# Conditioned RMS-norm gated feed-forward with 8-bit activation codes and ternary weights

A Trainium2 kernel in Tile, and a series of changes to it. Each change is traced through the code, then its result is given.

For each batch the kernel forms gate and value blocks on the PE array, either directly (`plain`) or as seven half-size products per block (`Slot`), from operands split into high and low float16 planes. Hidden values go into `H`, a ring of `NSLOT` = 18 slots, and are scaled per token to integer codes that are stored as bfloat16 in `q_view(b)`, a view of the half `b % 2` of `R` that earlier holds that batch's token planes. While batch b computes, the `Filler` lists issue the last pair's maxima, the scaling and the copies of batch b - 1, and `Pair` runs its down projection against ternary weights in `wd`. After the last batch, `half_steps` gives a list `work` of scale and copy steps, which `do` issues by index between the remaining `Pair` stages of the batch before. Under `tc.manual_schedule()` the code sets the order of issue, and tracked dependences between reads and writes order the engines.

## The inputs

The reference program's inputs, by name, type and shape:

~~~text
x: float32 [4, 1024, 512]
cond_256: float32 [4, 128]
L0_cond_norm_w: float32 [512, 128]
L0_cond_up_w: float32 [4096, 512]
L0_cond_down_w: float32 [512, 2048]
~~~

## The kernel

This version passes the check below. Parts that the changes do not touch are left out, as marked.

~~~python
from contextlib import ExitStack
from itertools import islice, zip_longest
import concourse.bass as bass
import concourse.tile as tile
from concourse import bass_isa, mybir
from concourse.masks import make_identity
from concourse._compat import with_exitstack
F32 = mybir.dt.float32
F16 = mybir.dt.float16
BF16 = mybir.dt.bfloat16
F8 = mybir.dt.float8e4
I32 = mybir.dt.int32
AF = mybir.ActivationFunctionType
ALU = mybir.AluOpType
AX = mybir.AxisListType
PSUM = bass.MemoryType.PSUM
P = 128
EXPONENT = 0x7F800000
MAGIC = 1.5 * 2.0**23
EPS = 1e-6
W_UP = 2.0**12
X_UP = 2.0**8
C_ALL = 7
PLACE = {4: 0, 5: 1, 6: 2, 2: 3, 3: 4, 0: 5, 1: 6}
Y_FROM, Y_TO = 3, 5
W_AT = {
    "B11": (0, 0), "B12": (0, 1), "B21": (1, 0), "B22": (1, 1),
    "T1": (2, 0), "T3": (2, 1), "T2": (3, 0), "T4": (3, 1),
}
@with_exitstack
def glu_quant_kernel(
    ctx: ExitStack,
    tc: tile.TileContext,
    x: bass.AP,
# ... lines 35 to 39 left out
):
    nc = tc.nc
    PE, ACT, DVE, POOL, SP = nc.tensor, nc.scalar, nc.vector, nc.gpsimd, nc.sync
    B, S, D = x.shape
    C = cond.shape[1]
    FF = down_w.shape[1]
    TOK = 512
    HALF = D // 2
    NA = TOK // P
    NK = D // P
    NJ = FF // P
    xf = x.flatten_outer_dims()
    of = out.flatten_outer_dims()
    xv = xf.rearrange("(b h a r) d -> b a r h d", b=B, h=2, a=NA)
    cpool = ctx.enter_context(tc.tile_pool(name="const", bufs=1))
    sm = ctx.enter_context(tc.tile_pool(name="small", bufs=2))
    wpool = ctx.enter_context(tc.tile_pool(name="work", bufs=2))
    psum = ctx.enter_context(tc.tile_pool(name="psum", bufs=2, space=PSUM))
    ident = cpool.tile([P, P], F32, name="ident")
    neghalf = cpool.tile([P, 4], F32, name="neghalf")
    DVE.memset(neghalf, -0.5)
    undo = cpool.tile([P, 8], F32, name="undo")
    undo_up = undo[:, :2]
    DVE.memset(undo_up, 1.0 / W_UP)
    emask = undo[:, 2:4].bitcast(I32)
    DVE.memset(emask, EXPONENT)
    w_pow = undo[:, 4:8].rearrange("p (t c) -> p t c", t=2)
    DVE.memset(w_pow[:, :, 1], 0.5 * 2.0**-100 / W_UP)
    unmagic = cpool.tile([P, 1], F32, name="unmagic")
    DVE.memset(unmagic, -MAGIC)
    one = cpool.tile([P, 1], F32, name="one")
    DVE.memset(one, 1.0)
    ones = one.to_broadcast([P, P])
    R = cpool.tile([P, 2, NA * 2048], F32, name="R")
    M_AT = NA * C_ALL * HALF
    NSLOT = NJ + 2
    H = cpool.tile([P, NSLOT, 2, TOK], F32, name="H")
    wd = cpool.tile([P, 2, 4, NJ // 2, P], BF16, name="wd")
    wd8 = wd.bitcast(F8).rearrange("p c k j (o y) -> p c k j o y", y=2)
    SXY = cpool.tile([P, 2, 7, 2, HALF], F16, name="SXY")
# ... lines 80 to 82 left out
    for n in (1, 2, 4, 8, 16):
        DVE.tensor_scalar(col[:, n : 2 * n], col[:, :n], float(n), None, ALU.add)
    DVE.transpose(row, col)
    DVE.memset(ident, 0.0)
# ... lines 87 to 93 left out
    def t_view(b):
        v = R[:, b % 2].bitcast(F16)[:, : NA * C_ALL * 2 * HALF]
        return v.rearrange("p (a c l k t) -> p a c l k t", a=NA, c=C_ALL, l=2, k=2)
    def q_view(b):
        v = R[:, b % 2].bitcast(BF16)
        return v.rearrange("p (a h j t) -> p a h j t", a=NA, h=2, j=NJ)
    def m_view(b, h):
        return R[:, b % 2, M_AT + TOK * h : M_AT + TOK * (h + 1)]
    XP = R[:, 0, 0:4096].bitcast(F16)
    XP = XP.rearrange("p (l k t) -> p l k t", l=2, k=NK)
# ... lines 104 to 107 left out
    FAST = NJ - 11
    T0 = wd.bitcast(F16).rearrange("p a b c d -> p (a b c d)")
    T0 = T0.rearrange("p (c l k t) -> p c l k t", c=4, l=2, k=2)
    KEPT = 3
    TURNED = range(NJ - KEPT, NJ)
    LATER = [NJ - 2, NJ - 1, NJ - 3, *range(NJ - KEPT)]
    def block(g):
        return g if g < NJ else LATER[g % NJ]
    def s_tile(g):
        if NJ <= g < NJ + KEPT:
            return s_tile(block(g))
        if g >= NJ:
            return SXY[:, (g + 1) % 2]
        return S_more if g % 3 == 2 else SXY[:, g % 3]
    def h_slots(g, n=1):
        s = g % NSLOT
        return H[:, s : s + n]
    def pow2_floor(t):
        ti = t.bitcast(I32)
        m = emask[: t.shape[0], : t.shape[-1]]
        DVE.tensor_tensor(ti, ti, m, ALU.bitwise_and)
    def bank(tag, bufs, shape=None, name=None):
        return psum.tile(shape or [P, TOK], F32, name=name or tag, tag=tag, bufs=bufs)
    def po_bank(name, shape=None):
        return bank("po", 3, shape, name)
    scT = cpool.tile([P, NK, B], F32, name="scT")
    dx = cpool.tile([P, B], F32, name="dx")
    ux = cpool.tile([P, B], F32, name="ux")
# ... lines 136 to 141 left out
    def cond_turn():
# ... lines 143 to 148 left out
        ACT.copy(nwT, pt)
    def cond_scale_rest(ps, ks):
        n = B - 1
        for k in ks:
# ... lines 153 to 156 left out
    def cond_first_row():
        pc = bank("B", 1, name="pc")
        PE.matmul(pc[:, :C], ones[:1, :], cn[:1], start=True, stop=True)
        return pc
# ... lines 161 to 165 left out
    def cond_largest(b0, b1):
# ... lines 167 to 169 left out
        mx = sm.tile([P, B], F32, name=f"mx_{b0}", tag="mx")[:, : b1 - b0]
# ... lines 171 to 174 left out
    def cond_over(mx, b0, b1, tag):
        pm = bank(tag, {"po": 3}.get(tag, 2), [B, P], f"pm_{b0}")[: b1 - b0]
        PE.transpose(pm, mx, ident)
        return pm
    def cond_range_steps(pm, b0, b1):
        n = b1 - b0
        dg = sm.tile([B, B], F32, name=f"dg_{b0}", tag="dg")[:n, :n]
        yield dg
        d4 = sm.tile([B, 1], F32, name=f"d4_{b0}", tag="d4")[:n]
# ... lines 184 to 190 left out
    def cond_range(pm, b0, b1):
        steps = cond_range_steps(pm, b0, b1)
        dg = next(steps)
        in_turn(steps)
        return dg
# ... lines 196 to 205 left out
    def cond_rows():
        pr = po_bank("pr", [NK * B, P])
        PE.transpose(pr, scT.rearrange("p k b -> p (k b)"), ident)
        return pr
    def cond_rows_copy(pr):
        rows = sm.tile([NK * B, P], F32, name="rows", bufs=1)
        DVE.tensor_copy(rows, pr)
        return rows
    def cond_load_scale(b):
        sc = wpool.tile([P, D], F32, name=f"sc_{b}", tag="sc", bufs=1)
# ... lines 216 to 220 left out
    def cond_bring(b, sc):
        DVE.tensor_scalar(sc, sc, ux[:, b : b + 1], None, ALU.mult)
    sw = cpool.tile([P, NJ, 2], F32, name="sw")
    sg0 = sm.tile([P, NJ, 2], F32, name="sg_0", tag="sg")
    up_v = up_w.rearrange("(t j p) d -> j p t d", t=2, p=P)
    W_SLOT = {1: 12, 2: 13, 0: 14}
    W_EARLY = {3: 11, 4: 6, 5: 7, 6: 9, 7: 10, 8: 11}
    ROW_SLOT = {2: 16, 3: 8, 4: 15, 5: 16}
    iv = {}
    pw = {}
    W_HERE = {9: 3584, 10: 4608, 11: 5632, 12: 7168}
    def wn(j):
        if j in W_HERE:
            return R[:, 1, W_HERE[j] : W_HERE[j] + 2 * D].rearrange("p (t d) -> p t d", t=2)
        return H[:, W_EARLY.get(j, W_SLOT[j % 3])]
# ... lines 236 to 242 left out
    BY_SUM = 3
    def row_place(j):
        return H[:, ROW_SLOT.get(j, 15 + j % 2)]
    def w_largest(j, t0=0, t1=2):
        t = slice(t0, t1)
        am = sm.tile([P, 2], F32, name=f"wam_{j}_{t0}", tag="wam")[:, t]
# ... lines 249 to 257 left out
    def w_factor_steps(j, am, t0=0, t1=2):
# ... lines 259 to 268 left out
        if j not in iv:
            iv[j] = sm.tile([P, 2], F32, name=f"iv_{j}", tag="iv", bufs=3)
        DVE.reciprocal(iv[j][:, t], sw[:, j, t])
    def in_turn(*steps):
        for _ in zip_longest(*steps):
            pass
    def w_factor(j, am, t0=0, t1=2):
        in_turn(w_factor_steps(j, am, t0, t1))
    def w_range(j, t0=0, t1=2):
        w_factor(j, w_largest(j, t0, t1), t0, t1)
# ... lines 279 to 284 left out
    ROWS = 2
    LATE = 6
# ... lines 287 to 303 left out
    def a_parts(j):
        s = s_tile(j)
        return s[:, 5:7], s[:, 3] if j >= ROWS else A21[:, j % 3], s[:, 4]
    def w_split(j):
        c = slice(int(j >= FAST), 4)
        n = row_place(j).bitcast(F16).rearrange("p t (n w f) -> p (t n) w f", n=2, w=2)
        return n[:, c], wn(j).rearrange("p t (n f) -> p (t n) f", n=2)[:, c]
    def w_rows_high(j):
        n, f = w_split(j)
        ACT.copy(n[:, :, 0], f)
    def w_rows_low(j):
        n, f = w_split(j)
        DVE.tensor_tensor(n[:, :, 1], f, n[:, :, 0], ALU.subtract)
# ... lines 317 to 330 left out
    def w_low(j, ts=(1, 0)):
        gate, a21, a22 = a_parts(j)
        g, v = (p.rearrange("p (n f) -> p n f", n=2) for p in pw[j])
        if 1 in ts:
            DVE.tensor_tensor(gate[:, :, 1], g, gate[:, :, 0], ALU.subtract)
        if 0 in ts:
            DVE.tensor_tensor(a21[:, 1], v[:, 0], a21[:, 0], ALU.subtract)
            DVE.tensor_tensor(a22[:, 1], v[:, 1], a22[:, 0], ALU.subtract)
    def s_sum(j, n, eng=POOL):
        v = wn(j).rearrange("p t (n f) -> p t n f", n=2)
        a11, a12, a21, a22 = v[:, 1, 0], v[:, 1, 1], v[:, 0, 0], v[:, 0, 1]
        o, m, l, op = (
            (0, a21, a22, ALU.add), (2, a11, a21, ALU.subtract),
            (1, sf[:, 0], a11, ALU.subtract), (3, a12, sf[:, 1], ALU.subtract),
        )[n]
        eng.tensor_tensor(sf[:, o], m, l, op)
    s_rows = {}
    def s_parts(j):
        if j >= FAST:
            if j not in s_rows:
                s_rows[j] = [
                    wpool.tile([P, 2, 2, HALF], F16, name=f"s_rows_{j}_{n}", tag="xr") for n in range(2)
# ... lines 353 to 357 left out
    def s_high(j, n):
        s, f = s_parts(j)[n]
        ACT.copy(s[:, :, 0], f)
    def s_low(j, n, eng=POOL):
        s, f = s_parts(j)[n]
        eng.tensor_tensor(s[:, :, 1], f, s[:, :, 0], ALU.subtract)
    def s_spill(j, n):
        s = s_tile(j)
# ... lines 366 to 377 left out
    def s_turn(j, n):
        SP.dma_start_transpose(
            s_tile(j)[:, 2 * n : 2 * n + 2].rearrange("p c w (k f) -> p (c w k) f", k=2),
            s_rows[j][n].rearrange("p c w f -> p (c w f)"),
        )
    def s_load(g, c0, c1, turn=False):
        s, d = s_tile(g)[:, c0:c1], s_dram[block(g), :, c0 * 2 * HALF : c1 * 2 * HALF]
        if turn and block(g) not in TURNED:
            SP.dma_start_transpose(s.rearrange("p c w (k f) -> p (c w k) f", k=2), d)
        else:
            SP.dma_start(out=s.rearrange("p c w f -> p (c w f)"), in_=d)
    LOADS = ((Y_TO, C_ALL), (0, Y_FROM, True), (Y_FROM + 1, Y_TO), (Y_FROM, Y_FROM + 1, True))
    def s_load_x(g):
        s_load(g, *LOADS[0])
        s_load(g, *LOADS[1])
    def s_load_y(g):
        s_load(g, *LOADS[2])
        s_load(g, *LOADS[3])
    wmean = cpool.tile([P, 1], F32, name="wmean")
    wsc = cpool.tile([P, 1], F32, name="wsc")
    wsum = cpool.tile([P, 2 * NK], F32, name="wsum")
    HF = FF // 2
    ND = 2 * NK
    D_HERE = 6
    dn = {}
    tn = {}
    def d_part(n):
        if n in (6, 7) and n not in dn:
            return R[:, 1, (n - 6) * HF : (n - 5) * HF]
        return dn[n]
    def d_at(n):
        return n // 4 + 2 * (n % 2), n // 2 % 2, n % 2
    def d_load(n):
        c, u, _ = d_at(n)
        SP.dma_start(out=d_part(n), in_=down_w[c * P : (c + 1) * P, u * HF : (u + 1) * HF])
    def d_sum(n):
        jk = wpool.tile([P, HF], BF16, name=f"djk_{n}", tag="gm" if n >= D_HERE else "sc", bufs=1)
        ACT.activation(jk, d_part(n), AF.Abs, accum_out=wsum[:, n : n + 1])
    def d_total():
        DVE.tensor_reduce(wmean, wsum, AX.X, ALU.add)
        POOL.partition_all_reduce(wmean, wmean, P, bass_isa.ReduceOp.add)
    def d_mean():
        DVE.tensor_scalar(wmean, wmean, 1.0 / (D * FF), 1e-5, ALU.mult, ALU.max)
        DVE.reciprocal(wsc, wmean)
    D_WD = {3: 2, 4: 1, 5: 3}
    def d_fetch(n):
# ... lines 424 to 426 left out
        else:
            tag = {0: "xn", 1: "xt", 2: "nx", 6: "xn", 7: "nx"}[n]
            dn[n] = wpool.tile([P, HF], F32, name=f"dn_{n}", tag=tag, bufs=1)
        d_load(n)
    def d_round(n):
        ACT.activation(dn[n], dn[n], AF.Copy, scale=wsc, bias=MAGIC)
    def d_sign(n):
        y = n % 2
        if y == 0:
            tn[n // 2] = wpool.tile([P, HF], BF16, name=f"tn_{n}", tag="xr")
        t8 = tn[n // 2].bitcast(F8).rearrange("p (f y) -> p f y", y=2)
        ACT.activation(t8[:, :, y], dn[n], AF.Sign, bias=unmagic, saturate=False)
    def d_turn(m):
        SP.dma_start_transpose(wd[:, m // 2, m % 2], tn[m])
    def w_block(name):
        k, y = W_AT[name]
        return wd8[:, :, k, :, :, y]
    D_SUMS = [("T1", "B12", "B11"), ("T2", "B22", "T1"), ("T3", "B22", "B12"), ("T4", "B21", "T2")]
    def d_sums(ns):
        for n, c in [(n, c) for n in ns for c in range(2)]:
            o, m, l = (w_block(name) for name in D_SUMS[n])
            DVE.tensor_tensor(o[:, c], m[:, c], l[:, c], ALU.subtract, saturate=False)
    def rsqrt(ssq, rs, eng=POOL):
        eng.tensor_scalar(ssq, ssq, 1.0 / D, EPS, ALU.mult, ALU.add)
        POOL.tensor_tensor(rs, ssq, neghalf[:, : rs.shape[-1]], ALU.pow)
    class Tokens:
        def __init__(self, b, a, at=None, nx_at=None):
            self.b, self.a = b, a
            if at is None:
                if b == 1 and a % 2:
                    v = wpool.tile([P, 2 * TOK], F32, name=f"xa_{b}_{a}", tag="am", bufs=1)
                    self.xn = v.rearrange("p (h d) -> p h d", h=2)
                else:
                    self.xn = wpool.tile([P, 2, D], F32, name=f"xn_{b}_{a}", tag="xn", bufs=1)
                self.xt = wpool.tile([P, 4, HALF], F32, name=f"xt_{b}_{a}", tag="xt", bufs=1)
# ... lines 462 to 467 left out
        def load(self):
            SP.dma_start(out=self.xn, in_=xv[self.b, self.a])
        def square(self, h):
            b, a = self.b, self.a
            if self.ssq is None:
                self.ssq = sm.tile([P, 2], F32, name=f"ssq_{b}_{a}", tag="ssq")
# ... lines 474 to 477 left out
        def root(self):
            self.rs = sm.tile([P, 2], F32, name=f"rs_{self.b}_{self.a}", tag="rs")
            rsqrt(self.ssq, self.rs)
        def norm(self):
            self.square(0)
            self.square(1)
            self.root()
        def scale(self, sc, h):
            xn, r = self.xn[:, h], self.rs[:, h : h + 1]
            if self.b == 1:
                DVE.scalar_tensor_tensor(xn, xn, r, sc, ALU.mult, ALU.mult)
            else:
                ACT.activation(xn, xn, AF.Copy, scale=r)
                POOL.tensor_tensor(xn, xn, sc, ALU.mult)
        def sum(self, n, eng=POOL):
            xn, xt = self.xn, self.xt
            b11, b21 = xn[:, 0, :HALF], xn[:, 0, HALF:]
            b12, b22 = xn[:, 1, :HALF], xn[:, 1, HALF:]
            o, m, l, op = (
                (3, b22, b12, ALU.subtract), (1, b12, b11, ALU.subtract),
                (2, xt[:, 3], b11, ALU.add), (0, b21, xt[:, 2], ALU.subtract),
            )[n]
            eng.tensor_tensor(xt[:, o], m, l, op)
# ... lines 501 to 512 left out
        def place(self):
            if self.nx_at is None and self.b == 1 and self.a:
                self.nx = toks[0].nx
            elif self.nx_at is None:
                self.nx = wpool.tile(
                    [P, C_ALL, 2, HALF], F16, name=f"nx_{self.b}_{self.a}", tag="nx", bufs=1
                )
            else:
                v = h_slots(self.nx_at, 2).bitcast(F16).rearrange("p s h t -> p (s h t)")
                self.nx = v[:, : C_ALL * 2 * HALF].rearrange(
                    "p (c l d) -> p c l d", c=C_ALL, l=2
                )
        def high(self, part=None):
# ... lines 526 to 529 left out
        def low(self, eng, part=None):
            for n, f in self.parts()[slice(part, None if part is None else part + 1)]:
                eng.tensor_tensor(n[:, :, 1], f, n[:, :, 0], ALU.subtract)
        def turn(self, part=None):
            c = slice(0, C_ALL) if part is None else (slice(0, 2), slice(2, 3), slice(3, 7))[part]
            SP.dma_start_transpose(
                t_view(self.b)[:, self.a, c].rearrange("p c l k t -> p (c l k) t"),
                self.nx[:, c].rearrange("p c l d -> p (c l d)"),
            )
    TERMS = [(w, 1 - w, k) for w in (1, 0) for k in range(2)] + [(0, 0, k) for k in range(2)]
    FIRST = {0: (0, 0), 1: (2, 0), 2: (2, 1)}
    def operand(b, c, l, k):
        if b:
            return t_view(b)[:, :, c, l, k, :]
        if c in FIRST:
            k0, h = FIRST[c]
            v = XP[:, l, k0 + k, h * TOK : (h + 1) * TOK]
        else:
            v = T0[:, c - 3, l, k]
        return v.rearrange("p (a t) -> p a t", t=P)
    def product(c, g, ps, start, stop):
        s = s_tile(g)[:, PLACE[c]]
        s = s.rearrange("p w (k f) -> p w k f", k=2)
        o = ps.rearrange("p (a t) -> p a t", t=P)
        for n, (w, l, k) in enumerate(TERMS):
            PE.matmul(
                o, s[:, w, k, :], operand(g // NJ, c, l, k),
                start=start and n == 0, stop=stop and n == len(TERMS) - 1,
                skip_group_check=True,
            )
    def plain(j, t, h, ps):
        gate, a21, a22 = a_parts(j)
        a = [gate[:, 0], gate[:, 1]] if t else [a21, a22]
# ... lines 563 to 566 left out
        for n, (w, l, k) in enumerate(terms):
            PE.matmul(
                ps, a[k // 2][:, w, k % 2, :], XP[:, l, k, h * TOK : (h + 1) * TOK],
                start=n == 0, stop=n == len(terms) - 1,
            )
    TMP = [H[:, 5], H[:, 9], H[:, 4], H[:, 10]]
    def t0_whole(m, k0, h, eng=DVE):
        v = XP[:, :, k0 : k0 + 2, h * TOK : (h + 1) * TOK]
        eng.tensor_tensor(TMP[m], v[:, 0], v[:, 1], ALU.add)
    def t0_sum(o, m, l, op, eng=DVE):
        eng.tensor_tensor(TMP[o], TMP[m], TMP[l], op)
    def t0_high(o, c):
        ACT.copy(T0[:, c, 0], TMP[o])
    def t0_low(o, c, eng=DVE):
        eng.tensor_tensor(T0[:, c, 1], TMP[o], T0[:, c, 0], ALU.subtract)
    sg = {0: sg0}
    def gains(b):
        sg[b] = sm.tile([P, NJ, 2], F32, name=f"sg_{b}", tag="sg")
        DVE.tensor_scalar(sg[b], sw, dx[:, b : b + 1], None, ALU.mult)
    def gain(g, t):
        return sg[g // NJ][:, block(g), t : t + 1]
    def h_half(g, h):
        if g >= NJ and g % NJ in (2, 3):
            g ^= 1
        return h_slots(g)[:, 0, h]
    def nothing():
        pass
    WHOLE = 4
    halves = {}
    def half_gate(j, h):
        tag = ("po", 3) if j == WHOLE else ("A", 2) if h or j == 1 else ("B", 1)
        halves[j, h] = [bank(*tag, name=f"pg_{j}_{h}")]
        plain(j, 1, h, halves[j, h][0])
    def half_gelu(j, h):
        t1 = wpool.tile([P, TOK], F32, name=f"g_{j}_{h}", tag="t1")
        ACT.activation(t1, halves[j, h][0], AF.Gelu, scale=gain(j, 1))
        halves[j, h].append(t1)
    def half_value(j, h):
        tag = ("po", 3) if j == WHOLE and not h else ("E", 2)
        halves[j, h].append(bank(*tag, name=f"pv_{j}_{h}"))
        plain(j, 0, h, halves[j, h][-1])
    def half_out(j, h):
        _, t1, pv = halves.pop((j, h))
        DVE.scalar_tensor_tensor(h_half(j, h), pv, gain(j, 0), t1, ALU.mult, ALU.mult)
    def plain_first(between):
        ps = {1: bank("B", 1, name="pg_0_0"), 0: bank("A", 2, name="pv_0_0")}
        gate, a21, a22 = a_parts(0)
        order = [(1, w, 0, k) for w in range(2) for k in range(2)]
# ... lines 615 to 626 left out
        t1 = wpool.tile([P, TOK], F32, name="g_0_0", tag="t1")
# ... lines 628 to 630 left out
    class Slot:
        def __init__(self, g):
            self.g = g
        def first(self):
            self.A = bank("A", 2, name=f"A_{self.g}")
            product(0, self.g, self.A, True, True)
        def first_copy(self):
            self.B = bank("B", 1, name=f"B_{self.g}")
            ACT.copy(self.B, self.A)
        def fourth(self):
            self.E = bank("E", 2, name=f"E_{self.g}")
            product(4, self.g, self.E, True, True)
        def fourth_copy(self):
            self.v = wpool.tile([P, TOK], F32, name=f"v_{self.g}", tag="v")
            ACT.copy(self.v, self.E)
        def fifth(self):
            product(5, self.g, self.A, False, True)
        def fifth_copy(self):
            self.t2 = wpool.tile([P, TOK], F32, name=f"t2_{self.g}", tag="t2")
            ACT.copy(self.t2, self.A)
        def second(self):
            product(1, self.g, self.B, False, True)
        def second_gelu(self):
            self.t1 = wpool.tile([P, TOK], F32, name=f"t1_{self.g}", tag="t1")
            ACT.activation(self.t1, self.B, AF.Gelu, scale=gain(self.g, 1))
        def third(self):
            product(3, self.g, self.A, False, True)
        def third_out(self):
            DVE.scalar_tensor_tensor(
                h_half(self.g, 0), self.A, gain(self.g, 0), self.t1, ALU.mult, ALU.mult
            )
        def gate(self):
            product(2, self.g, self.E, False, True)
        def gate_sum(self):
            DVE.tensor_tensor(self.t2, self.E, self.t2, ALU.add)
        def gate_gelu(self):
            ACT.activation(self.t2, self.t2, AF.Gelu, scale=gain(self.g, 1))
        def value(self):
            product(6, self.g, self.A, False, True)
        def value_sum(self):
            DVE.tensor_tensor(self.v, self.A, self.v, ALU.add)
        def value_out(self):
            DVE.scalar_tensor_tensor(
                h_half(self.g, 1), self.v, gain(self.g, 0), self.t2, ALU.mult, ALU.mult
            )
# ... lines 676 to 708 left out
    def pair_max(b, i, h):
        v = h_slots(b * NJ + 2 * i, 2)[:, :, h].rearrange("p j t -> p t j")
        m = m_view(b, h)
        if i == 0:
            return [lambda: DVE.tensor_reduce(m, v, AX.X, ALU.max, apply_absolute_value=True)]
        gm = []
        def largest():
            gm.append(wpool.tile([P, TOK], F32, name=f"gm_{b}_{i}_{h}", tag="gm", bufs=1))
            DVE.tensor_reduce(gm[0], v, AX.X, ALU.max, apply_absolute_value=True)
        return [largest, lambda: DVE.tensor_tensor(m, m, gm[0], ALU.max)]
    ready = sm.tile([P, 1], F32, name="ready", bufs=1)
    DVE.memset(ready, 0.0)
    def get_ready():
        POOL.partition_all_reduce(ready, ready, P, bass_isa.ReduceOp.max)
    def am_tile(b):
        return wpool.tile([P, 2 * TOK], F32, name=f"am_{b}", tag="am", bufs=1)
    def token_max(b, h, am):
        c = slice(h * TOK, (h + 1) * TOK)
        POOL.partition_all_reduce(am[:, c], m_view(b, h), P, bass_isa.ReduceOp.max)
    def token_scale(h, am):
        c = slice(h * TOK, (h + 1) * TOK)
        yield 0.5, lambda: DVE.tensor_scalar(
            am[:, c], am[:, c], 1e-5, 1.0 / 127.0, ALU.max, ALU.mult
        )
        def part(n):
            c = slice(n * P, (n + 1) * P)
            return lambda: DVE.reciprocal(am[:, c], am[:, c])
        for n in range(h * NA, (h + 1) * NA):
            yield 0.9, part(n)
    FOLD = 16
    def token_row(h, am):
        few = sm.tile([P, TOK // FOLD], F32, name=f"few_{h}", tag="few")[:FOLD]
        v = am[0:1, h * TOK : (h + 1) * TOK]
        SP.dma_start(out=few, in_=v.rearrange("o (p n) -> o p n", p=FOLD))
        return few
    def token_fold(h, few):
        row = wpool.tile([P, TOK], F32, name=f"row_{h}", tag="gm", bufs=1)[0:1]
        DVE.tensor_scalar(few, few, 1e-5, 1.0 / 127.0, ALU.max, ALU.mult)
        DVE.reciprocal(few, few)
        SP.dma_start(out=row.rearrange("o (p n) -> o p n", p=FOLD), in_=few)
        return row
    def token_spread(b, h, row, am):
        c = slice(h * TOK, (h + 1) * TOK)
        POOL.partition_broadcast(am[:, c], row, P)
        SP.dma_start(out=am_dram[b : b + 1, c], in_=row)
    def token_turn(b, am, h0=0, h1=2):
        c = slice(h0 * TOK, h1 * TOK)
        SP.dma_start(out=am_dram[b : b + 1, c], in_=am[0:1, c])
    def token_undo(b, dq, h0=0, h1=2):
        n = slice(h0 * NA, h1 * NA)
        v = am_dram[b : b + 1, h0 * TOK : h1 * TOK].rearrange("o (n p) -> p (o n)", p=P)
        SP.dma_start(out=dq[:, n], in_=v)
        def bring():
            DVE.reciprocal(dq[:, n], dq[:, n])
            DVE.tensor_scalar(dq[:, n], dq[:, n], wmean, None, ALU.mult)
        return bring
    def grid_of(b, i, h):
        g = b * NJ + 2 * i
        lo, hi = sorted((block(g), block(g + 1)))
        return h_slots(g, 2)[:, :, h], q_view(b)[:, :, h, lo : hi + 1 : hi - lo]
    def by_tile(v):
        return v.rearrange("p j (a t) -> p a j t", a=NA)
    def quant_scale(b, i, h, s, whole=True):
        v, _ = grid_of(b, i, h)
        r = s[:, h * TOK : (h + 1) * TOK].rearrange("p (o t) -> p o t", o=1)
        DVE.tensor_tensor(v.bitcast(I32) if whole else v, v, r.to_broadcast([P, 2, TOK]), ALU.mult)
    def quant_round(b, i, h):
        v, q = grid_of(b, i, h)
        DVE.tensor_scalar(q, by_tile(v), MAGIC, MAGIC, ALU.add, ALU.subtract)
    def quant_copy(b, i, h):
        v, q = grid_of(b, i, h)
        ACT.copy(q, by_tile(v.bitcast(I32)))
    def rows_of(b, h, a):
        r = b * S + h * TOK + a * P
        return slice(r, r + P)
    def down_load(b, h, a):
        xr = wpool.tile([P, D], F32, name=f"xr_{b}_{h}_{a}", tag="xr")
        SP.dma_start(out=xr, in_=xf[rows_of(b, h, a), :])
        return xr
    def down_mm(b, h, a, po, js, y0=0, y1=2):
        q = q_view(b)
        n = NJ // 2
# ... lines 791 to 798 left out
    def down_end(b, h, a, po, xr, dq, c=slice(None), eng=SP):
        n = h * NA + a
        DVE.scalar_tensor_tensor(xr, po, dq[:, n : n + 1], xr, ALU.mult, ALU.add)
        eng.dma_start(out=of[rows_of(b, h, a), c], in_=xr)
    class Pair:
        def __init__(self, b, a):
            self.b, self.a = b, a
            self.s = {}
        def part(self, h, u, dt=BF16):
            v = R[:, self.b % 2].bitcast(dt)
            v = v.rearrange("p (a h u n) -> p a h u n", a=NA, h=2, u=2)
            return v[:, self.a, h, u]
        def sum1(self, place):
            self.s[1] = place.bitcast(BF16)
            DVE.tensor_tensor(self.s[1], self.part(1, 0), self.part(1, 1), ALU.add)
        def sums(self, place2=None, place4=None):
            a11, a12, a21 = self.part(0, 0), self.part(0, 1), self.part(1, 0)
            self.s[2] = place2.bitcast(F16) if place2 is not None else self.part(0, 0, F16)
            self.s[4] = place4.bitcast(F16) if place4 is not None else self.part(0, 1, F16)
            DVE.tensor_tensor(a21, a11, a21, ALU.subtract)
            DVE.tensor_tensor(self.s[2], self.s[1], a11, ALU.subtract)
            DVE.tensor_tensor(self.s[4], a12, self.s[2], ALU.subtract)
            self.s[3] = a21
        def product(self, w, name, bank, half, start, stop):
            w = w.rearrange("p (j t) -> p j t", t=P)
            t = w_block(name)
            n = NJ // 2
            for j in range(n):
                m, po = t[:, :, j], bank[:, half * HALF : (half + 1) * HALF]
                po = po.rearrange("p (c o) -> p c o", c=2)
                PE.matmul(
                    po, w[:, j], m, start=start and j == 0, stop=stop and j == n - 1,
                    skip_group_check=True,
                )
        def first(self, banks):
            self.banks = k1, _, k3 = banks
            self.product(self.s[1], "T1", k3, 0, True, True)
            self.product(self.part(0, 0), "B11", k3, 1, True, True)
            m1 = k3[:, HALF:].rearrange("p (y o) -> p y o", y=1).to_broadcast([P, 2, HALF])
            ACT.copy(k1.rearrange("p (y o) -> p y o", y=2), m1)
        def third(self, xrs, dq, now=True):
            k1, k2, k3 = self.banks
            self.xrs, self.dq = xrs, dq
            self.product(self.part(0, 1), "B21", k1, 0, False, True)
            self.product(self.s[2], "T2", k1, 1, False, True)
            ACT.copy(k2[:, HALF:], k1[:, HALF:])
            self.apart = not now
            if now:
                self.third_onto()
        def third_onto(self):
            for h in range(2):
                self.onto(h, self.banks[2][:, :HALF], slice(HALF, D))
        def fourth(self):
            k1, k2, _ = self.banks
            if self.apart:
                self.third_onto()
            self.product(self.s[4], "B22", k1, 1, False, True)
            self.product(self.s[3], "T3", k2, 1, False, True)
            ACT.copy(k2[:, :HALF], k2[:, HALF:])
            self.onto(0, k1, slice(None))
        def fifth(self):
            k2 = self.banks[1]
            self.product(self.part(1, 1), "T4", k2, 0, False, True)
            self.onto(1, k2, slice(None))
            for h in range(2):
                SP.dma_start(out=of[rows_of(self.b, h, self.a), :], in_=self.xrs[h])
        def onto(self, h, v, c):
            n = h * NA + self.a
            xr = self.xrs[h][:, c]
            DVE.scalar_tensor_tensor(xr, v, self.dq[:, n : n + 1], xr, ALU.mult, ALU.add)
    ctx.enter_context(tc.manual_schedule())
    start_t = sm.tile([P, 1], F32, name="start_t", bufs=1)
    eps = sm.tile([P, 1], F32, name="eps", bufs=1)
# ... lines 872 to 881 left out
    ssq0 = sm.tile([P, 8], F32, name="ssq0", bufs=1)
    rs0 = sm.tile([P, 8], F32, name="rs0", bufs=1)
# ... lines 884 to 889 left out
    def rsqrt_root(n, m):
        z = sm.tile([P, m], F32, name=f"newton_{n}", bufs=1)
        ACT.activation(z, ssq0[:, n : n + m], AF.Sqrt, scale=1.0 / D, bias=eps)
        return z
    def rsqrt_steps(n, m, z):
        t, y = ssq0[:, n : n + m], rs0[:, n : n + m]
        ms = sm.tile([P, m], F32, name=f"mean_sq_{n}", bufs=1)
# ... lines 897 to 911 left out
    def first_turn(n, pts):
        for k in range(NK):
            c = (n % NA) * P
            PE.transpose(pts[k][:, c : c + P], X0[:, n, k * P : (k + 1) * P], ident)
    def first_high(h, k, pt):
        c = slice(h * TOK, (h + 1) * TOK)
        ACT.activation(XP[:, 0, k, c], pt, AF.Copy, scale=scT[:, k, 0:1])
# ... lines 919 to 923 left out
    def keep_warm(n, pz=None):
        pz = pz or bank("A", 2, name="pz")
        for i in range(n):
            PE.matmul(pz, warm[:, :P], warm, start=True, stop=True)
# ... lines 928 to 1004 left out
    D_LATE = [
# ... lines 1006 to 1013 left out
    D_MOVES = {
# ... lines 1015 to 1029 left out
    def token_load(a):
        toks[a] = Tokens(1, a)
        toks[a].load()
    def keep(name, f):
        def go(*at):
            made[name] = f(*at)
        return go
    def range_of(j):
        ams[j] = w_largest(j)
    def lm(i, h, n):
        if n == 0:
            made["m", i, h] = pair_max(0, i, h)
        made["m", i, h][n]()
    def t0_order(n):
        T0_SUMS[n]()
# ... lines 1045 to 1049 left out
    SLOTS = {g: Slot(g) for g in range(FAST, NJ)}
    live[NJ - 1] = SLOTS[NJ - 1]
    BOTH = (POOL, DVE)
    STEPS = {
# ... lines 1054 to 1085 left out
    SLOT_STEPS = (
# ... lines 1087 to 1090 left out
    def take(steps):
        for step in steps.split():
            name, *at = step.split(".")
            STEPS[name](*map(int, at))
    FIRST_BATCH = """
# ... lines 1096 to 1161 left out
        t_turn.2.1 slot.15.2 slot.14.12 t_low.3.2 s_low.15.1 slot.14.15 t_high.3.1 t_turn.3.0 max.4.1.0
        s_turn.15.1 t_turn.3.2 slot.13.12 t_low.3.1 slot.15.4 max.4.1.1 slot.14.9 max.5.1.0 t_turn.3.1 d_fetch.0
        d_fetch.4 slot.15.5 slot.15.3 max.5.1.1 slot.15.6 d_fetch.1 slot.15.13 slot.15.14 d_fetch.2 slot.13.15
        max.6.1.0 max.6.1.1 slot.15.7 s_spill.3.2 d_fetch.3 s_spill.14.0 max.6.0.0 s_spill.2.2 d_fetch.5
        max.6.0.1
    """
    plain_first({6: second_part, 16: second_slot})
    take(FIRST_BATCH)
    PIECES = [
        (0, 0), (0, 1), (1, 0), (1, 1), (2, 0), (2, 1), (3, 1), (4, 1), (5, 1), (6, 1), (7, 1),
        (3, 0), (4, 0), (5, 0), (6, 0), (7, 0),
    ]
    BY_VECTOR = {(0, 0), (0, 1), (1, 0), (4, 0), (6, 0), (7, 0), (7, 1)}
    MORE = {(2, 1), (3, 1), (5, 0), (4, 1), (3, 0)}
    DOWN = {10: 0, 11: 1, 12: 2, 13: 3}
    SLOT_US = 9.07
    PAIR_US = 6.2 - 5.1
    D_SUM_AT = {(1, 9): ((0,), (2,)), (1, 10): ((1, 3), ())}
    D_SUM_US = 2.3
    OWN_US = 3.0
    KEPT_US = {7: 3.0, 8: 3.0}
    class Filler:
        def __init__(self):
            self.items = []
        def add(self, slot, cost, f, due=None):
            self.items.append((slot, cost, f, due))
        def run(self, now, budget):
            n = 0
            while n < len(self.items):
                slot, cost, f, due = self.items[n]
                assert due is None or now <= due, (now, due)
                if slot > now or (cost > budget and due != now):
                    n += 1
                    if slot <= now:
                        break
                    continue
                del self.items[n]
                budget -= cost
                f(now)
            return budget
    AFTER = {"x": "y", "y": "z"}
    def after(now, n=1):
        j, p = now
        for _ in range(n):
            j, p = (j, AFTER[p]) if p in AFTER else (j + 1, "x")
        return j, p
    def add_pair(dve, act, b, i, h, at, then=None):
        steps = pair_max(b, i, h)
        for n, f in enumerate(steps):
            def go(now, f=f, last=n == len(steps) - 1):
                f()
                if last and then:
                    then(now)
            dve.add(at, 1.25 if n == 0 else 0.72, go)
    def add_pieces(dve, act, b, s, pieces, at):
        by_vector = BY_VECTOR if b else BY_VECTOR | MORE
        for i, h in pieces:
            slot = min(2 * i + 2, min(DOWN) - (2 if h else 1))
            def go(now, i=i, h=h, slot=slot):
                quant_scale(b, i, h, s, (i, h) not in by_vector)
                if (i, h) in by_vector:
                    quant_round(b, i, h)
                else:
                    act.add(after(now), 1.05, lambda now: quant_copy(b, i, h), (slot, "y"))
            cost = 1.29 + (0.8 if (i, h) in by_vector else 0)
            dve.add(at, cost, go, (slot, "z" if (i, h) in by_vector else "x"))
    spare = []
    def old_places(a):
        if a == 0:
            v = wpool.tile([P, 2, D], F32, name="sq_0", tag="xn", bufs=1)
            u = wpool.tile([P, 4, HALF], F32, name="sr_0", tag="xt", bufs=1)
            u = u.rearrange("p n d -> p (n d)")
            spare.append(u[:, D:])
            return v[:, 0], v[:, 1], u[:, :D]
        if a == 1:
            v = wpool.tile([P, C_ALL, 2, HALF], F16, name="sq_1", tag="nx", bufs=1)
            v = v.rearrange("p c l d -> p (c l d)").bitcast(F32)
            return [v[:, n * D : (n + 1) * D] for n in range(3)]
        v = h_slots(B * NJ, 2).rearrange("p s h t -> p (s h) t")
        spare.append(v[:, 3])
        return [v[:, n] for n in range(3)]
    state = {}
    for b in range(1, B):
        dve, act = Filler(), Filler()
        if b > 1:
            gains(b)
        am = am_tile(b - 1)
        dq = state[b - 1] = sm.tile([P, 2 * NA], F32, name=f"dq_{b}", tag="dq")
        if b == 1:
            for at, f, n in D_LATE:
                act.add(at, 1.1, lambda now, f=f, n=n: f(n))
        last_pair = NJ // 2 - 1
        for h in range(2):
            add_pair(
                dve, act, b - 1, last_pair, h, (0, "xz"[h]),
                lambda now, h=h: token_max(b - 1, h, am),
            )
        for h in range(2):
            for cost, f in token_scale(h, am):
                dve.add((1, "x"), cost, lambda now, f=f: f())
            if b == 1 and h == 0:
                dve.add((1, "z"), 0.2, lambda now: d_mean())
        add_pieces(dve, act, b - 1, am, PIECES, (2, "x"))
        for i in range(NJ // 2 - 1):
            for h in range(2):
                add_pair(dve, act, b, i, h, (2 * i + 3, "x"))
        steps = {}
        pairs = {}
        if b == 1:
            steps[1, "z"] = [(d_total, (0.1, 0))]
        if b + 1 < B:
# ... lines 1273 to 1281 left out
            ]
            for a, (at, nx_at, places) in enumerate(plan):
                def make(a=a, at=at, nx_at=nx_at, b=b):
                    toks[a] = Tokens(b + 1, a, at, nx_at)
                    toks[a].load()
                fs = [
# ... lines 1288 to 1297 left out
        for j in range(NJ):
# ... lines 1299 to 1328 left out
            def next_pair():
                if b + 1 < B and j + 1 in DOWN:
                    pairs[j + 1] = Pair(b - 1, DOWN[j + 1])
                    pairs[j + 1].sum1(h_slots(g + 1)[:, 0, 0])
            def more_sums():
                next_pair()
                d_sums(late_sums)
# ... lines 1336 to 1351 left out
            if b + 1 == B and j in DOWN and DOWN[j] < 3:
                pairs[DOWN[j]] = Pair(b - 1, DOWN[j])
                places = old_places(DOWN[j])
                pairs[DOWN[j]].sum1(places[0])
                pairs[DOWN[j]].sums(*places[1:])
            if j == 4:
                token_turn(b - 1, am)
# ... lines 1359 to 1362 left out
            if j == NJ - 1:
                get_ready()
            elif b == 1 and j == 0:
                get_ready()
            slot(g, lambda: run("x"), lambda: run("y"), lambda: run("z"), early, mid)
            if not down:
                loads()
        assert not act.items and not dve.items, (b, dve.items, act.items)
    b = B - 1
    am = am_tile(b)
    dq = sm.tile([P, 2 * NA], F32, name="dq_end", tag="dq")
    last = NJ // 2 - 1
    XO = SXY.rearrange("p s c w f -> p (s c w f)").bitcast(F32)
    OLD_AT = {(0, 1): 1792, (1, 1): 2304, (0, 2): 2816, (1, 2): 0, (0, 3): 512}
    old_x = {}
    def old_load(h, a):
        if (h, a) in OLD_AT:
            at = OLD_AT[h, a]
            xr = XO[:, at : at + D]
            SP.dma_start(out=xr, in_=xf[rows_of(b - 1, h, a), :])
        else:
# ... lines 1384 to 1394 left out
    def old_first(a):
        old[a].first(old_banks(a))
    def old_third(a):
        old[a].third([old_x[h, a] for h in range(2)], state[b - 1])
    for at in ((0, 0), (1, 0), (0, 1), (1, 1), (0, 2)):
        old_load(*at)
    old_first(0)
    def half_max(h):
        for f in pair_max(b, last, h):
            f()
        token_max(b, h, am)
# ... lines 1406 to 1408 left out
        old_third(0)
        old_first(1)
        old[0].fourth()
        old[3].sum1(spare[0])
        row = token_fold(0, few)
        old_third(1)
        old[0].fifth()
        old[3].sums(*spare[1:])
        token_spread(b, 0, row, am)
    def half_steps(h):
        for i in range(NJ // 2):
            yield lambda i=i: quant_scale(b, i, h, am)
            yield lambda i=i: quant_copy(b, i, h)
    XR = R[:, (b - 1) % 2, 0 : 2 * NA * D].rearrange("p (n d) -> p n d", d=D)
    def last_loads():
        for n in range(2 * NA):
            SP.dma_start(out=XR[:, n], in_=xf[rows_of(b, n // NA, n % NA), :])
    work = list(half_steps(0))
    def do(*ns):
        for n in ns:
            work[n]()
    slot(B * NJ, x=first_half, mid=(nothing, lambda: (old_first(2), do(0)), nothing))
    for at in ((1, 2), (0, 3)):
        old_load(*at)
    old_load(1, 3)
    old[1].fourth()
    do(1, 2)
    old_third(2)
    do(3)
    old[1].fifth()
    old_first(3)
    do(4)
    half_max(1)
    few = token_row(1, am)
    old[2].fourth()
    old_third(3)
    do(5)
    old[2].fifth()
    do(6)
    old[3].fourth()
    row = token_fold(1, few)
    do(7, 8)
    token_spread(b, 1, row, am)
    last_loads()
    do(*range(9, 16))
    work = list(half_steps(1))
    bring_dq = [token_undo(b, dq, 0, 1)]
# ... lines 1456 to 1484 left out
_INS = ["x", "cond_256", "L0_cond_norm_w", "L0_cond_up_w", "L0_cond_down_w"]
_OUTS = [((4, 1024, 512), "float32")]
def kernel(**inputs):
# ... lines 1488 to 1494 left out
    for name in _INS:
        a = _np.ascontiguousarray(inputs[name])
        arrays[f"in_{name}_dram"] = a
        args.append(nc.dram_tensor(f"in_{name}_dram", a.shape, _mybir.dt.from_np(a.dtype), kind="ExternalInput").ap())
    for i, (shape, dtype) in enumerate(_OUTS):
        dt = _mybir.dt.from_np(_np.dtype(dtype))
        args.append(nc.dram_tensor(f"out_{i}_dram", shape, dt, kind="ExternalOutput").ap())
# ... lines 1502 to 1507 left out
~~~

## The check

Each version is built for the chip and then run in the instruction-level simulator with its race detector on. The run must end, and the outputs must be finite and agree with the reference within bounds. A version can fail by a data race (a PSUM bank conflict among them), a semaphore race, a deadlock, NaN or inf, wrong values, a read of memory that it has not written, or a refusal by the build. The simulator fills memory that was never written with NaN and refuses most reads of bytes that still belong to an earlier tile. Tile gives a tile its slot at its first write; tiles of one tag take their slots in the order in which the code first writes them, while other ready work may be reordered; a deadlock over slots is found when the kernel is built.

## Change 1, to the kernel above

This one passes the check and is taken as given; a later change starts from it.

~~~diff
--- before.py
+++ after.py
@@ -768,13 +768,10 @@
         return h_slots(g, 2)[:, :, h], q_view(b)[:, :, h, lo : hi + 1 : hi - lo]
     def by_tile(v):
         return v.rearrange("p j (a t) -> p a j t", a=NA)
-    def quant_scale(b, i, h, s, whole=True):
+    def quant_scale(b, i, h, s):
         v, _ = grid_of(b, i, h)
         r = s[:, h * TOK : (h + 1) * TOK].rearrange("p (o t) -> p o t", o=1)
-        DVE.tensor_tensor(v.bitcast(I32) if whole else v, v, r.to_broadcast([P, 2, TOK]), ALU.mult)
-    def quant_round(b, i, h):
-        v, q = grid_of(b, i, h)
-        DVE.tensor_scalar(q, by_tile(v), MAGIC, MAGIC, ALU.add, ALU.subtract)
+        DVE.tensor_tensor(v.bitcast(I32), v, r.to_broadcast([P, 2, TOK]), ALU.mult)
     def quant_copy(b, i, h):
         v, q = grid_of(b, i, h)
         ACT.copy(q, by_tile(v.bitcast(I32)))
@@ -1214,17 +1211,15 @@
                     then(now)
             dve.add(at, 1.25 if n == 0 else 0.72, go)
     def add_pieces(dve, act, b, s, pieces, at):
-        by_vector = BY_VECTOR if b else BY_VECTOR | MORE
         for i, h in pieces:
             slot = min(2 * i + 2, min(DOWN) - (2 if h else 1))
-            def go(now, i=i, h=h, slot=slot):
-                quant_scale(b, i, h, s, (i, h) not in by_vector)
-                if (i, h) in by_vector:
-                    quant_round(b, i, h)
-                else:
-                    act.add(after(now), 1.05, lambda now: quant_copy(b, i, h), (slot, "y"))
-            cost = 1.29 + (0.8 if (i, h) in by_vector else 0)
-            dve.add(at, cost, go, (slot, "z" if (i, h) in by_vector else "x"))
+            start, end = (slot, "x"), (slot, "y")
+            if slot + 1 == min(DOWN):
+                start, end = (slot - 1, "z"), (slot, "x")
+            def go(now, i=i, h=h, end=end):
+                quant_scale(b, i, h, s)
+                act.add(after(now), 1.05, lambda now: quant_copy(b, i, h), end)
+            dve.add(at, 1.29, go, start)
     spare = []
     def old_places(a):
         if a == 0:
@@ -1434,12 +1429,12 @@
     old[1].fourth()
     do(1, 2)
     old_third(2)
-    do(3)
     old[1].fifth()
     old_first(3)
     do(4)
     half_max(1)
     few = token_row(1, am)
+    do(3)
     old[2].fourth()
     old_third(3)
     do(5)
~~~

## Change 2, to the kernel above

~~~diff
--- before.py
+++ after.py
@@ -19,7 +19,7 @@
 MAGIC = 1.5 * 2.0**23
 EPS = 1e-6
 W_UP = 2.0**12
-X_UP = 2.0**8
+X_UP = 2.0**7
 C_ALL = 7
 PLACE = {4: 0, 5: 1, 6: 2, 2: 3, 3: 4, 0: 5, 1: 6}
 Y_FROM, Y_TO = 3, 5
@@ -60,7 +60,7 @@
     DVE.memset(neghalf, -0.5)
     undo = cpool.tile([P, 8], F32, name="undo")
     undo_up = undo[:, :2]
-    DVE.memset(undo_up, 1.0 / W_UP)
+    DVE.memset(undo_up, 2.0 / W_UP)
     emask = undo[:, 2:4].bitcast(I32)
     DVE.memset(emask, EXPONENT)
     w_pow = undo[:, 4:8].rearrange("p (t c) -> p t c", t=2)
@@ -387,7 +387,15 @@
         else:
             SP.dma_start(out=s.rearrange("p c w f -> p (c w f)"), in_=d)
     LOADS = ((Y_TO, C_ALL), (0, Y_FROM, True), (Y_FROM + 1, Y_TO), (Y_FROM, Y_FROM + 1, True))
+    TWO = range(4, 14)
+    TWO_1 = TWO.start // 2
+    def in_two(g):
+        return g // NJ == B - 1 and g % NJ in TWO
     def s_load_x(g):
+        if in_two(g):
+            s_load(g, Y_TO + 1, C_ALL)
+            s_load(g, 1, Y_FROM, True)
+            return
         s_load(g, *LOADS[0])
         s_load(g, *LOADS[1])
     def s_load_y(g):
@@ -547,7 +555,7 @@
         else:
             v = T0[:, c - 3, l, k]
         return v.rearrange("p (a t) -> p a t", t=P)
-    def product(c, g, ps, start, stop):
+    def product(c, g, ps, start, stop, n0=0, n1=6):
         s = s_tile(g)[:, PLACE[c]]
         s = s.rearrange("p w (k f) -> p w k f", k=2)
         o = ps.rearrange("p (a t) -> p a t", t=P)
@@ -768,14 +776,16 @@
         return h_slots(g, 2)[:, :, h], q_view(b)[:, :, h, lo : hi + 1 : hi - lo]
     def by_tile(v):
         return v.rearrange("p j (a t) -> p a j t", a=NA)
-    def quant_scale(b, i, h, s, whole=True):
+    def quant_scale(b, i, h, s):
         v, _ = grid_of(b, i, h)
         r = s[:, h * TOK : (h + 1) * TOK].rearrange("p (o t) -> p o t", o=1)
-        DVE.tensor_tensor(v.bitcast(I32) if whole else v, v, r.to_broadcast([P, 2, TOK]), ALU.mult)
+        DVE.tensor_tensor(v.bitcast(I32), v, r.to_broadcast([P, 2, TOK]), ALU.mult)
     def quant_round(b, i, h):
         v, q = grid_of(b, i, h)
-        DVE.tensor_scalar(q, by_tile(v), MAGIC, MAGIC, ALU.add, ALU.subtract)
-    def quant_copy(b, i, h):
+        DVE.tensor_copy(q, by_tile(v.bitcast(I32)))
+    def quant_up(b, i, h):
+        return
+    def quant_down(b, i, h):
         v, q = grid_of(b, i, h)
         ACT.copy(q, by_tile(v.bitcast(I32)))
     def rows_of(b, h, a):
@@ -1218,11 +1228,12 @@
         for i, h in pieces:
             slot = min(2 * i + 2, min(DOWN) - (2 if h else 1))
             def go(now, i=i, h=h, slot=slot):
-                quant_scale(b, i, h, s, (i, h) not in by_vector)
+                quant_scale(b, i, h, s)
                 if (i, h) in by_vector:
                     quant_round(b, i, h)
                 else:
-                    act.add(after(now), 1.05, lambda now: quant_copy(b, i, h), (slot, "y"))
+                    act.add(after(now), 1.05, lambda now: quant_up(b, i, h), (slot, "y"))
+                    act.add(after(now), 1.05, lambda now: quant_down(b, i, h), (slot, "y"))
             cost = 1.29 + (0.8 if (i, h) in by_vector else 0)
             dve.add(at, cost, go, (slot, "z" if (i, h) in by_vector else "x"))
     spare = []
@@ -1418,7 +1429,13 @@
     def half_steps(h):
         for i in range(NJ // 2):
             yield lambda i=i: quant_scale(b, i, h, am)
-            yield lambda i=i: quant_copy(b, i, h)
+            if i in ((1, 4, 7) if h else (2, 7)):
+                yield lambda i=i: quant_round(b, i, h)
+            else:
+                def rounds(i=i):
+                    quant_up(b, i, h)
+                    quant_down(b, i, h)
+                yield rounds
     XR = R[:, (b - 1) % 2, 0 : 2 * NA * D].rearrange("p (n d) -> p n d", d=D)
     def last_loads():
         for n in range(2 * NA):
@@ -1434,12 +1451,13 @@
     old[1].fourth()
     do(1, 2)
     old_third(2)
-    do(3)
+    quant_up(b, 1, 0)
     old[1].fifth()
     old_first(3)
     do(4)
     half_max(1)
     few = token_row(1, am)
+    quant_down(b, 1, 0)
     old[2].fourth()
     old_third(3)
     do(5)
~~~

The change halves `X_UP`, doubles `undo_up`, shortens `s_load_x` for the last batch's `TWO` blocks, gives `product` two parameters, and splits `quant_copy` into `quant_up` and `quant_down`. Two things are to be checked: whether every plane of `s_tile(g)` that `product` reads for a block in `TWO` holds that block's data, and whether `undo_up` cancels the new `X_UP` wherever either enters a gain.

`NJ` is 16, as `PIECES` runs over pairs 0 to 7. `s_tile(g)` has seven planes, and `LOADS` fills 5 and 6, then 0 to 2, then 4, then 3. For batch 3 and `g % NJ` from 4 to 13 the new branch loads `s_load(g, Y_TO + 1, C_ALL)`, plane 6, and `s_load(g, 1, Y_FROM, True)`, planes 1 and 2, and returns. `s_load_y` adds 4 and 3. `PLACE` sends product 0 to plane 5 and product 4 to plane 0. `Slot.first` and `Slot.fourth` still ask for them, and the loop over `TERMS` ignores `n0` and `n1`.

At g = 52 the tile is `SXY[:, 1]`, last loaded in full for g = 50. Planes 5 and 0 there belong to block 13 (`LATER[2]`), while the other five belong to block 1 (`LATER[4]`). The seven products no longer add up to one matrix product.

`X_UP` halves and `undo_up` doubles. A power of two in a gain cannot supply missing planes, so ten blocks of batch 3 carry finite, wrong hidden values.

Verdict: it gives wrong values.

Result: the version gave wrong values.

~~~text
output 0 (4, 1024, 512): relative error 1.579e+02 (under 2e-2 is asked for); farthest at (3, 826, 506): -2847.2841796875 for 1.877249002456665
~~~

## Change 3, on top of change 1

~~~diff
--- before.py
+++ after.py
@@ -768,10 +768,13 @@
         return h_slots(g, 2)[:, :, h], q_view(b)[:, :, h, lo : hi + 1 : hi - lo]
     def by_tile(v):
         return v.rearrange("p j (a t) -> p a j t", a=NA)
-    def quant_scale(b, i, h, s):
+    def quant_scale(b, i, h, s, whole=True):
         v, _ = grid_of(b, i, h)
         r = s[:, h * TOK : (h + 1) * TOK].rearrange("p (o t) -> p o t", o=1)
-        DVE.tensor_tensor(v.bitcast(I32), v, r.to_broadcast([P, 2, TOK]), ALU.mult)
+        DVE.tensor_tensor(v.bitcast(I32) if whole else v, v, r.to_broadcast([P, 2, TOK]), ALU.mult)
+    def quant_round(b, i, h):
+        v, q = grid_of(b, i, h)
+        DVE.tensor_scalar(q, by_tile(v), MAGIC, MAGIC, ALU.add, ALU.subtract)
     def quant_copy(b, i, h):
         v, q = grid_of(b, i, h)
         ACT.copy(q, by_tile(v.bitcast(I32)))
@@ -1429,12 +1432,12 @@
     old[1].fourth()
     do(1, 2)
     old_third(2)
+    do(3)
     old[1].fifth()
     old_first(3)
     do(4)
     half_max(1)
     few = token_row(1, am)
-    do(3)
     old[2].fourth()
     old_third(3)
     do(5)
~~~

The change restores the `whole` parameter of `quant_scale` and the function `quant_round`, and moves `do(3)` back to directly after `old_third(2)`. Two things are to be checked: whether every call of `quant_scale` leaves int32 values in the `H` slots that `quant_copy` reads as `I32`, and whether `do(3)` runs exactly once, after the `quant_scale` of the same pair in `do(1, 2)`.

`quant_scale` again writes to `v.bitcast(I32) if whole else v`, with `whole=True` as the default. `add_pieces` calls `quant_scale(b, i, h, s)` and `half_steps` calls `quant_scale(b, i, h, am)`. Neither passes `whole`, so the vector engine leaves int32 in the slots, which is the form that `quant_copy` reads through `by_tile(v.bitcast(I32))`. Neither of them calls the restored `quant_round`.

`half_steps(0)` yields 16 entries, scale and copy in turn: `work[2]` is the scale of pair 1 and `work[3]` its copy. The calls name 0, then 1 and 2, 3, 4, 5, 6, 7 and 8, and 9 to 15, each once, before `work` becomes the list of half 1.

Between `do(1, 2)` and `do(3)` stands `old_third(2)`. It reads batch 2's codes in `R[:, 0]` and the sum `s[2]` in `H` slot 10 (64 % 18), and writes PSUM and rows in `SXY`. Pair 1 of batch 3 sits in slots 50 % 18 = 14 and 15. The copy depends on the scale's write there and finds it intact.

Verdict: it passes the check.

Result: the version passed the check.

## Change 4, on top of change 3

~~~diff
--- before.py
+++ after.py
@@ -1171,8 +1171,6 @@
         (0, 0), (0, 1), (1, 0), (1, 1), (2, 0), (2, 1), (3, 1), (4, 1), (5, 1), (6, 1), (7, 1),
         (3, 0), (4, 0), (5, 0), (6, 0), (7, 0),
     ]
-    BY_VECTOR = {(0, 0), (0, 1), (1, 0), (4, 0), (6, 0), (7, 0), (7, 1)}
-    MORE = {(2, 1), (3, 1), (5, 0), (4, 1), (3, 0)}
     DOWN = {10: 0, 11: 1, 12: 2, 13: 3}
     SLOT_US = 9.07
     PAIR_US = 6.2 - 5.1
@@ -1432,12 +1430,12 @@
     old[1].fourth()
     do(1, 2)
     old_third(2)
-    do(3)
     old[1].fifth()
     old_first(3)
     do(4)
     half_max(1)
     few = token_row(1, am)
+    do(3)
     old[2].fourth()
     old_third(3)
     do(5)
~~~

The change deletes the sets `BY_VECTOR` and `MORE` and moves `do(3)` from after `old_third(2)` to after `token_row(1, am)`. Two things are to be checked: whether no remaining line that executes reads `BY_VECTOR` or `MORE`, and whether nothing between the old and new positions of `do(3)` overwrites the `H` slots it reads or needs the part of `q_view(b)` it writes.

In the version it starts from, `add_pieces` takes `slot` from `i`, `h` and `min(DOWN)`, sets `start` and `end` from it, and its `go` always calls `quant_scale` and adds a `quant_copy`. The assignment to `by_vector`, which read both sets, is already gone there. Deleting the sets alters no route and no deadline.

`work[3]` is `quant_copy(b, 1, 0)` with b = 3. It reads half 0 of `H` slots 50 % 18 = 14 and 15, scaled by `do(1, 2)`. The calls it now follows write elsewhere. `old[1].fifth()` writes PSUM and rows in `SXY`, and `old_first(3)` writes PSUM. `do(4)` scales slots 16 and 17. `half_max(1)` reads slots 8 and 9 and writes `gm`, `m_view(3, 1)` and the second half of `am`. `token_row(1, am)` fills `few`.

The codes go to half 0 of `R[:, 1]`, columns a * 2048 to a * 2048 + 1023, so none lies above 7167, while `m_view(3, 1)` is 7680 to 8191. The old pairs read `R[:, 0]`. The copy allocates no tile, so no slot order changes either.

Verdict: it passes the check.

Result: the version passed the check.
